# A change to a kernel

A Trainium2 kernel in raw Bass. Each change is traced through the code before it is run; then its result is given, and at the end why.

## The inputs

From the reference program:

~~~python
kernel_name = 'mk_vit_tower_postln_d2_tok_img256_r4_d77a67'
~~~

The reference program's inputs, by name, type and shape:

~~~text
x: float32 [8, 1, 1024, 64]
L0_tok_d_gamma_batched: float32 [1024, 1024]
L0_tok_Wq: float32 [64, 64]
L0_tok_bq: float32 [64]
L0_tok_Wk: float32 [64, 64]
L0_tok_bk: float32 [64]
L0_tok_Wv: float32 [64, 64]
L0_tok_bv: float32 [64]
L0_tok_Wo: float32 [64, 64]
L0_tok_bo: float32 [64]
L0_tok_prelu_a: float32 []
L0_attn_in_proj_w: float32 [256, 64]
L0_attn_conv_w: float32 [128, 1, 4]
L0_attn_conv_b: float32 [128]
L0_attn_sel_w: float32 [48, 128]
L0_attn_dt_w: float32 [128, 16]
L0_attn_dt_b: float32 [128]
L0_attn_A: float32 [128, 16]
L0_attn_D_param: float32 [128]
L0_attn_out_w: float32 [64, 128]
L0_ffn_gate_w: float32 [64, 16]
L0_ffn_gate_b: float32 [16]
L0_ffn_w1: float32 [16, 64, 128]
L0_ffn_w2: float32 [16, 64, 128]
L0_ffn_w3: float32 [16, 128, 64]
L1_attn_w_qkv: float32 [192, 64]
L1_attn_w_proj: float32 [64, 64]
L1_attn_b_proj: float32 [64]
L1_attn_rel_bias: float32 [127]
L1_ffn_route_id: int32 [64]
L1_ffn_Wi: float32 [128, 64]
L1_ffn_bi: float32 [128]
L1_ffn_Wr: float32 [2, 16, 128, 128]
L1_ffn_br: float32 [2, 16, 128]
L1_ffn_Ws: float32 [2, 1, 128, 128]
L1_ffn_bs: float32 [2, 1, 128]
L1_ffn_Wo: float32 [64, 128]
L1_ffn_bo: float32 [64]
~~~

## The kernel

This version passes the check below. Parts that the changes do not touch are left out, as marked.

~~~python
from contextlib import ExitStack
import numpy as np
import concourse.bass as bass
from concourse import mybir
F32 = mybir.dt.float32
BF16 = mybir.dt.bfloat16
I32 = mybir.dt.int32
ALU = mybir.AluOpType
ACT = mybir.ActivationFunctionType
AX = mybir.AxisListType
P = 128
B, T, D = 8, 1024, 64
PAIRS = B // 2
NT = T // P
CH = 512
NC = T // CH
E = 128
NS = 16
NX = 16
HID = 128
WS, H, HD = 64, 8, 8
NW = T // WS
LAYERS = 2
EPS = 1e-5
WCOL = HID + 1
PER = dict(
    x_loaded=16, w_routed=16 * LAYERS * 2 * NT, stored=16,
    q_ps=NC, k_ps=NC, vw_ps=2, qk_sb=2 * NC, vw_sb=2, scores=2 * NT, masked=2 * NT, retained=2 * NT,
    y_ready=2, yT_ps=2, h0_ready=2,
    xin_ps=2, xin_sb=2, z_ps=2, z_ready=2, conv_ready=2, xc_ready=2, sel_ps=2, dt_ps=2, sel_hi=2, sel_split=2,
# ... lines 31 to 37 stand in the diff
    proj_ps=NW // 2,
    f_in_ps=2, f0_ready=2, l0_ps=2, l1_ps=2, l0_first=1, l0_second=1, l1_first=1, l1_second=1, f_out_ps=1,
    r_ready=8, centred=8, squared=8, var_ps=8, ln_log=8, rstd=8, h_ready=8,
)
def build_tower(nc, i, out):
    with ExitStack() as ctx:
        def sb(name, shape, dt=F32):
            return ctx.enter_context(nc.sbuf_tensor(name, shape, dt))
        sem = {n: ctx.enter_context(nc.semaphore(n)) for n in PER}
        loaded = ctx.enter_context(nc.semaphore("loaded"))
# ... lines 48 to 53 stand in the diff
        dve_chain = ctx.enter_context(nc.semaphore("dve_chain"))
        act_chain = ctx.enter_context(nc.semaphore("act_chain"))
        pair_done = ctx.enter_context(nc.semaphore("pair_done"))
        decayT = sb("decayT", [P, NT, T])
        wq_bd = sb("wq_bd", [P, P])
        wk_bd = sb("wk_bd", [P, P])
        wvo_bd = sb("wvo_bd", [P, P])
        wvT = sb("wvT", [D, D])
        wo_tok = sb("wo_tok", [D, D])
        vec = sb("vec", [P, i["vec"].shape[1]])
        rows = sb("rows", [P, i["rows"].shape[1]])
        in_proj = sb("in_proj", [P, 2 * E])
        selT = sb("selT", [P, P])
        sel_dt = sb("sel_dt", [NS, E])
        dt_wT = sb("dt_wT", [NS, E])
# ... lines 69 to 76 stand in the diff
        av_bd = sb("av_bd", [P, P])
# ... lines 78 to 87 stand in the diff
        average = consts[:, 2 * P:3 * P]
        head_mask = consts[:, 3 * P:3 * P + H]
        order = consts[:, 3 * P + H:3 * P + H + NX]
        VEC = {n: k for k, n in enumerate(i["vec_names"])}
        def v(name, k=0):
            return vec[:, VEC[name] + k:VEC[name] + k + 1]
        vo_row = sb("vo_row", [P, P])
# ... lines 95 to 127 stand in the diff
        g1 = sb("g1", [P, NT * 2])
        g2 = sb("g2", [P, NT * 2])
        acc = y_tok
        vb = sb("vb", [P, NW, H // 2, 2, 2, HD + 1])
        qb = scratch[:, 8:10].rearrange("p a (w q) -> p (a w) q", q=P)
        rmax = sb("rmax", [P, 2, H])
        rsum = sb("rsum", [P, 2, H])
        ps = ctx.enter_context(nc.psum_tensor("ps", [P, 8, CH], F32))
        def banks(k, n=2):
            return ps[:, k:k + n, :].rearrange("p a b -> p (a b)")
# ... lines 138 to 140 left out
        def att_shift(w):
            return rs[:, (w % 2) * CH:(w % 2 + 1) * CH]
        def att_prob(w):
            return xc[:, 0, (w % 2) * CH:(w % 2 + 1) * CH]
        def att_probT(w):
            return zs[:, 0, (w % 2) * CH:(w % 2 + 1) * CH]
        def att_out(m):
            return xc[:, 1, (m % 2) * P:(m % 2 + 1) * P]
# ... lines 149 to 154 stand in the diff
            return scratch[:, 2 * l + g]
        def at(pair, name, n):
            return pair * PER[name] + n
        def link(e, chain, per_pair, pair, count, ins):
            count[0] += 1
            ins.then_inc(chain, 1)
# ... lines 161 to 192 stand in the diff
                for g in range(2):
                    for j in range(NT):
                        expert = sp.value_load(route[:, bass.ds(pair * (2 * NT) + (g * NT + j), 1)],
                                               min_val=0, max_val=NX - 1)
                        for l in range(LAYERS):
                            sp.dma_start(w_ring[:, l, g, j, :], table_dram[:, l, bass.ds(expert, 1), :])\
                              .then_inc(sem["w_routed"], 16)
                sp.wait_ge(sem["h_ready"], at(pair, "h_ready", 8))
                sp.dma_start(out[:, bass.ts(pair, T)], h[4][:, :]).then_inc(sem["stored"], 16)
# ... lines 202 to 236 stand in the diff
                    pool.wait_ge(sem["gated"], at(pair, "gated", k + 1))
                    if k >= 8:
                        pool.wait_ge(sem["summed"], at(pair, "summed", k - 7))
                    a = acc[:, 4 * c:4 * c + 4, g, :]
                    pool.tensor_tensor(a, a, gated_out(k), ALU.add).then_inc(sem["summed"], 1)
                for w in range(NW):
# ... lines 243 to 245 left out
                    pool.tensor_tensor(
                        att_shift(w).rearrange("p (a b) -> p a b", a=H),
                        att_bias(w).rearrange("p (a b) -> p a b", a=H),
                        rmax[:, w % 2, :].unsqueeze(2).to_broadcast([P, H, WS]),
# ... lines 250 to 256 stand in the diff
            pe.matmul(ps[:, 2, 0:E], sel_dt[:, :], dt_wT[:, :], start=True, stop=True).then_inc(fold_ps, 1)
            pe.wait_ge(fold_sb, 1)
            with pe.Fori(0, PAIRS) as pair:
                mm = pe.matmul
                def norm(k):
                    for c in range(NC):
                        cols = slice(c * CH, (c + 1) * CH)
                        pe.wait_ge(sem["r_ready"], at(pair, "r_ready", 2 * k + 2))
                        mm(ps[:, 4 + c, :], centre, res[:, cols], start=True, stop=True).then_inc(sem["centred"], 1)
                    for c in range(NC):
                        cols = slice(c * CH, (c + 1) * CH)
                        pe.wait_ge(sem["squared"], at(pair, "squared", 2 * k + c + 1))
                        mm(ps[:, 6 + c, :], average, sq[:, cols], start=True, stop=True).then_inc(sem["var_ps"], 1)
# ... lines 270 to 282 left out
                def scores(k):
                    g, s = divmod(k, NT)
                    half = slice(D * g, D * g + D)
                    pe.wait_ge(sem["qk_sb"], at(pair, "qk_sb", 2 * NC))
# ... lines 287 to 293 left out
                for k in range(2 * NT):
# ... lines 295 to 299 left out
                    for t in range(NT):
                        m = mm(ps[:, 4 + g, t * D:(t + 1) * D], scratch[:, k % 4, t * P:(t + 1) * P],
# ... lines 302 to 313 stand in the diff
                    if g:
                        pe.wait_ge(sem["xin_sb"], at(pair, "xin_sb", 1))
                    for c in range(NC):
                        m = mm(ps[:, c, :], in_proj[half, 0:E], h[0][half, c * CH:(c + 1) * CH], start=True, stop=True)
# ... lines 318 to 320 left out
                    for c in range(NC):
# ... lines 322 to 324 left out
                for g in range(2):
# ... lines 326 to 333 left out
                    for c in range(NC):
                        m = mm(ps[:, 6 + c, :], w_dt[:, :], xc[:, g, c * CH:(c + 1) * CH], start=True, stop=True)
                    m.then_inc(sem["dt_ps"], 1)
                def spread(k):
                    g, n = divmod(k, NS)
                    pe.wait_ge(sem["sel_split"], at(pair, "sel_split", 2))
                    pe.wait_ge(sem["z_ready"], at(pair, "z_ready", 2))
# ... lines 341 to 376 stand in the diff
                    m = mm(ps[:, 6, t * 2 * NX:(t + 1) * 2 * NX], h[1][:, t * P:(t + 1) * P], gate_bd[:, :],
                           start=True, stop=True)
                m.then_inc(sem["logit_ps"], 1)
# ... lines 380 to 392 stand in the diff
                    if k + 1 < 4 * NX:
                        hidden(k + 1)
                    pe.wait_ge(sem["hidden"], at(pair, "hidden", k + 1))
                    if k >= 2:
                        pe.wait_ge(sem["gated"], at(pair, "gated", k - 1))
                    for t in range(4):
                        m = mm(ps[:, 4 + k % 2, t * D:(t + 1) * D],
                               scratch[:, 3 + k % 3, t * P:(t + 1) * P], w3[:, e, :], start=True, stop=True)
                    m.then_inc(sem["expert_ps"], 1)
                pe.wait_ge(sem["summed"], at(pair, "summed", 4 * (NX - 1)))
# ... lines 403 to 407 left out
                pe.wait_ge(sem["h_ready"], at(pair, "h_ready", 4))
# ... lines 409 to 421 left out
                def att_scores(w):
                    pe.wait_ge(sem["q_blocks"], at(pair, "q_blocks", 2 * NC))
# ... lines 424 to 448 left out
                def att_out_turn(m_):
                    pe.wait_ge(sem["normed"], at(pair, "normed", 2 * m_ + 2))
                    pe.transpose(ps[:, 4 + m_ % 2, 3 * P:4 * P], att_out(m_), ident).then_inc(sem["outT_ps"], 1)
# ... lines 452 to 471 left out
                pe.wait_ge(sem["h_ready"], at(pair, "h_ready", 6))
                for g in range(2):
                    half = slice(D * g, D * g + D)
# ... lines 475 to 490 left out
                for g in range(2):
                    pe.wait_ge(sem["l1_first"], at(pair, "l1_first", 1))
                    pe.wait_ge(sem["l1_second"], at(pair, "l1_second", 1))
                    for c in range(NC):
                        m = mm(ps[D * g:D * g + D, c, :], foT[:, :], ffn_in(2, g)[:, c * CH:(c + 1) * CH],
                               start=True, stop=True)
                m.then_inc(sem["f_out_ps"], 1)
# ... lines 498 to 504 stand in the diff
            act.activation(wvo_bd[D:P, D:P], ps[D:P, 0, 0:D], ACT.Copy)
            for g in range(2):
                act.activation(vo_row[:, g * D:(g + 1) * D], ps[:, 1, 0:D], ACT.Copy)
            act.activation(w_dt[:, :], ps[:, 2, 0:E], ACT.Copy).then_inc(fold_sb, 1)
            with act.Fori(0, PAIRS) as pair:
                count[0] = 0
                def then(ins):
                    link(act, act_chain, per, pair, count, ins)
                def norm(k):
# ... lines 514 to 517 left out
                    for c in range(NC):
                        cols = slice(c * CH, (c + 1) * CH)
                        act.wait_ge(sem["var_ps"], at(pair, "var_ps", 2 * k + c + 1))
                        then(act.activation(rs[:, cols], ps[:, 6 + c, :], ACT.Ln, bias=v("eps")))
                        act.activation(rs[:, cols], rs[:, cols], ACT.Exp, scale=-0.5).then_inc(sem["rstd"], 1)
# ... lines 523 to 535 left out
                for g in range(2):
                    act.wait_ge(sem["xin_ps"], at(pair, "xin_ps", g + 1))
                    act.activation(xpad[:, g, 3:3 + T], banks(0), ACT.Copy).then_inc(sem["xin_sb"], 1)
                    act.wait_ge(sem["z_ps"], at(pair, "z_ps", g + 1))
                    act.activation(zs[:, g, :], banks(2), ACT.Silu).then_inc(sem["z_ready"], 1)
                for g in range(2):
                    act.wait_ge(sem["conv_ready"], at(pair, "conv_ready", g + 1))
                    act.activation(xc[:, g, :], scratch[:, g], ACT.Silu, bias=v("conv_b")).then_inc(sem["xc_ready"], 1)
# ... lines 544 to 549 stand in the diff
                    act.activation(scratch[:, 2 + g], scratch[:, 2 + g], ACT.Ln, bias=v("one")).then_inc(sem["dt_ln"], 1)
                act.wait_ge(sem["u_ready"], at(pair, "u_ready", 2))
                for k in range(2 * NS):
# ... lines 553 to 563 stand in the diff
                for k in range(4 * NX):
                    act.wait_ge(sem["hh_ps"], at(pair, "hh_ps", k + 1))
# ... lines 566 to 571 stand in the diff
                    for g in range(2):
                        half = slice(D * g, D * g + D)
                        act.activation(qb[half, NW // 2 * c:NW // 2 * (c + 1), D * g:D * g + WS],
                                       ps[half, c, :].rearrange("p (a b) -> p a b", b=WS), ACT.Copy,
                                       scale=float(HD) ** -0.5).then_inc(sem["q_blocks"], 1)
                act.wait_ge(sem["ak_ps"], at(pair, "ak_ps", 2))
                for hh in range(H):
                    act.activation(kb[:, :, hh, :], banks(2).rearrange("p (a b) -> p a b", b=WS), ACT.Copy,
                                   scale=head_mask[:, hh:hh + 1]).then_inc(sem["k_blocks"], 1)
                for s in range(NW + 4):
                    if s < NW:
# ... lines 583 to 585 left out
                        act.activation(att_prob(s), att_shift(s), ACT.Exp).then_inc(sem["att_exp"], 1)
                    if 0 <= s - 1 < NW:
# ... lines 588 to 591 left out
                        act.activation(att_probT(w), ps[:, 2 + w % 2, :], ACT.Copy).then_inc(sem["probT_sb"], 1)
# ... lines 593 to 600 left out
                for g in range(2):
                    act.wait_ge(sem["f_in_ps"], at(pair, "f_in_ps", g + 1))
                    act.activation(ffn_in(0, g), banks(2 * g), ACT.Relu, bias=v("bi")).then_inc(sem["f0_ready"], 1)
                for l in range(LAYERS):
                    act.wait_ge(sem["l0_ps" if l == 0 else "l1_ps"], at(pair, "l0_ps" if l == 0 else "l1_ps", 1))
                    for t in range(NT):
                        m = act.activation(ffn_in(l + 1, 0)[:, t * P:(t + 1) * P],
                                           ps[:, (4 if l == 0 else 0) + t // 4, (t % 4) * P:(t % 4 + 1) * P],
                                           ACT.Relu, bias=w_ring[:, l, 0, t, HID:HID + 1])
                    m.then_inc(sem["l0_first" if l == 0 else "l1_first"], 1)
                norm(3)
# ... lines 612 to 623 stand in the diff
                    link(dve, dve_chain, per, pair, count, ins)
                def norm(k):
                    for c in range(NC):
                        cols = slice(c * CH, (c + 1) * CH)
                        dve.wait_ge(sem["rstd"], at(pair, "rstd", 2 * k + c + 1))
                        m = dve.tensor_tensor(h[k + 1][:, cols], ps[:, 4 + c, :], rs[:, cols], ALU.mult)
                        m.then_inc(sem["h_ready"], 1)
                dve.wait_ge(pair_done, pair + 1)
                for c in range(2):
                    dve.wait_ge(sem["vw_ps"], at(pair, "vw_ps", c + 1))
                    dve.tensor_tensor(vw[:, 4 * c:4 * c + 4, :], ps[:, 6 + c, :].rearrange("p (a b) -> p a b", a=4),
# ... lines 635 to 645 stand in the diff
                    yn = y_neg[:, :, g, :]
                    then(dve.tensor_tensor(y, ps[:, 4 + g, :].rearrange("p (a b) -> p a b", a=NT),
                                           bo_row.unsqueeze(1).to_broadcast([P, NT, D]), ALU.add))
                    then(dve.tensor_scalar(yn, y, 0.0, v("prelu"), ALU.min, ALU.mult))
                    dve.scalar_tensor_tensor(out=y, in0=y, scalar=0.0, in1=yn, op0=ALU.max, op1=ALU.add)\
                       .then_inc(sem["y_ready"], 1)
                for g in range(2):
                    dve.wait_ge(sem["xin_sb"], at(pair, "xin_sb", g + 1))
# ... lines 654 to 661 left out
                for g in range(2):
                    dve.wait_ge(sem["sel_hi"], at(pair, "sel_hi", g + 1))
                    left = scratch[:, 6 + g]
# ... lines 665 to 669 left out
                    arg = scratch[:, 4 + g]
                    then(dve.tensor_scalar(arg, banks(6), v("dt_b"), None, ALU.add))
                    dve.scalar_tensor_tensor(out=scratch[:, 2 + g], in0=arg, scalar=-1.0, in1=arg,
                                             op0=ALU.mult, op1=ALU.min).then_inc(sem["dt_neg"], 1)
                for g in range(2):
                    dve.wait_ge(sem["dt_ln"], at(pair, "dt_ln", g + 1))
# ... lines 676 to 688 stand in the diff
                    g, n = divmod(k, NS)
                    if k + 1 < 2 * NS:
# ... lines 691 to 701 stand in the diff
                                                 in1=banks(6), op0=ALU.mult, op1=ALU.add).then_inc(sem["y_read"], 1)
                        dve.wait_ge(sem["y_read"], at(pair, "y_read", gg + 1))
                        dve.tensor_tensor(u[:, gg, :], xpad[:, gg, 3:3 + T], zs[:, gg, :], ALU.mult)\
                           .then_inc(sem["gated_y"], 1)
                for g in range(2):
                    half = slice(D * g, D * g + D)
# ... lines 708 to 713 stand in the diff
                    return t[:, :].unsqueeze(2).to_broadcast([P, G, NX])
                order_b = order.unsqueeze(1).to_broadcast([P, G, NX])
                then(dve.tensor_tensor(logits[:, :, :], ps[:, 6, 0:G * NX].rearrange("p (a b) -> p a b", a=G),
                                       gate_row.unsqueeze(1).to_broadcast([P, G, NX]), ALU.add))
                then(dve.tensor_reduce(m1[:, :], logits[:, :, :], AX.X, ALU.max))
                then(dve.tensor_tensor(hit[:, :, :], logits[:, :, :], wide(m1), ALU.is_equal))
                then(dve.tensor_tensor(hit[:, :, :], hit[:, :, :], order_b, ALU.mult))
                then(dve.tensor_reduce(mo[:, :], hit[:, :, :], AX.X, ALU.max))
# ... lines 722 to 726 left out
                dve.tensor_copy(g1[:, :], g2[:, :]).then_inc(sem["top_diff"], 1)
# ... lines 728 to 731 left out
                dve.wait_ge(sem["top_exp"], at(pair, "top_exp", 1))
# ... lines 733 to 739 left out
                def gate(k):
                    e, gc = divmod(k, 4)
                    g, c = divmod(gc, NC)
                    dve.wait_ge(sem["expert_ps"], at(pair, "expert_ps", k + 1))
                    if k >= 6:
                        dve.wait_ge(sem["summed"], at(pair, "summed", k - 5))
                    dve.tensor_tensor(gated_out(k) if e else acc[:, 4 * c:4 * c + 4, g, :],
                                      ps[:, 4 + k % 2, 0:4 * D].rearrange("p (a b) -> p a b", a=4),
                                      gates_v[:, 4 * c:4 * c + 4, g, e:e + 1].to_broadcast([P, 4, D]),
                                      ALU.mult).then_inc(sem["gated"], 1)
                for k in range(4 * NX):
                    dve.wait_ge(sem["silu_ready"], at(pair, "silu_ready", k + 1))
                    if k >= 3:
                        dve.wait_ge(sem["expert_ps"], at(pair, "expert_ps", k - 2))
                    dve.tensor_tensor(scratch[:, 3 + k % 3, 0:CH], scratch[:, k % 2, 0:CH], ps[:, 2 + k % 2, :],
                                      ALU.mult).then_inc(sem["hidden"], 1)
# ... lines 756 to 759 left out
                for c in range(NC):
                    cols = slice(c * CH, (c + 1) * CH)
                    dve.tensor_tensor(res[:, cols], h[1][:, cols], ps[:, c, :], ALU.add).then_inc(sem["r_ready"], 1)
                norm(1)
                dve.wait_ge(sem["h_ready"], at(pair, "h_ready", 4))
# ... lines 765 to 768 left out
                for a in range(2):
                    half = slice(D * a, D * a + D)
                    for g in range(2):
                        dve.tensor_copy(vb[half, :, :, g, a, 0:HD], av[half, :, g, :, :]).then_inc(sem["v_blocks"], 1)
                def att_norm(m_):
# ... lines 774 to 777 left out
                    for g in range(2):
                        half = slice(D * g, D * g + D)
# ... lines 780 to 782 left out
                    for g in range(2):
                        half = slice(D * g, D * g + D)
# ... lines 785 to 802 left out
                for c in range(NC):
                    cols = slice(c * CH, (c + 1) * CH)
                    dve.scalar_tensor_tensor(out=res[:, cols], in0=ps[:, 6 + c, :], scalar=v("b_proj"),
                                             in1=h[2][:, cols], op0=ALU.add, op1=ALU.add).then_inc(sem["r_ready"], 1)
                norm(2)
                for l in range(LAYERS):
                    dve.wait_ge(sem["l0_ps" if l == 0 else "l1_ps"], at(pair, "l0_ps" if l == 0 else "l1_ps", 2))
                    for t in range(NT):
                        m = dve.tensor_scalar(ffn_in(l + 1, 1)[:, t * P:(t + 1) * P],
                                              ps[:, (6 if l == 0 else 2) + t // 4, (t % 4) * P:(t % 4 + 1) * P],
                                              w_ring[:, l, 1, t, HID:HID + 1], 0.0, ALU.add, ALU.max)
                    m.then_inc(sem["l0_second" if l == 0 else "l1_second"], 1)
                dve.wait_ge(sem["f_out_ps"], at(pair, "f_out_ps", 1))
                for c in range(NC):
                    cols = slice(c * CH, (c + 1) * CH)
                    dve.scalar_tensor_tensor(out=res[:, cols], in0=ps[:, c, :], scalar=v("bo"),
                                             in1=h[3][:, cols], op0=ALU.add, op1=ALU.add).then_inc(sem["r_ready"], 1)
                norm(3)
# ... lines 821 to 829 stand in the diff
    import concourse.bacc as _bacc
    from concourse import mybir as _mybir
    from concourse.bass_utils import run_bass_kernel_spmd as _run
    a = {k: _np.asarray(x) for k, x in a.items()}
    f32 = _np.float32
    def col(x):
        x = x.reshape(-1)
# ... lines 837 to 848 left out
    windows = _np.lib.stride_tricks.sliding_window_view(a["L1_attn_rel_bias"], WS)[::-1]
    rows = _np.concatenate([
        _np.broadcast_to(a["L0_tok_bo"], (P, D)), _np.broadcast_to(a["L0_ffn_gate_b"], (P, NX)),
        _np.concatenate([windows, windows])], axis=1)
    part = _np.arange(P)
    same = (part[:, None] // D == part[None, :] // D).astype(f32)
    head = (part[:, None] % D // HD == _np.arange(H)[None, :]).astype(f32)
# ... lines 856 to 864 stand in the diff
    br = a["L1_ffn_br"].transpose(2, 0, 1)[..., None]
    arrays = dict(
        xT=a["x"].reshape(2, PAIRS, T, D).transpose(0, 3, 1, 2).reshape(P, PAIRS * T),
        decayT=a["L0_tok_d_gamma_batched"].T.reshape(NT, P, T).transpose(1, 0, 2),
        wq=a["L0_tok_Wq"], wk=a["L0_tok_Wk"], wvT=a["L0_tok_Wv"].T, wo_tok=a["L0_tok_Wo"],
# ... lines 870 to 876 stand in the diff
        .transpose(1, 0, 2).reshape(1, B * NT),
    )
    nc = _bacc.Bacc("TRN2", target_bir_lowering=False, num_devices=1)
    maps, ins = {}, {}
    for name, x in arrays.items():
        x = _np.ascontiguousarray(x)
        maps[f"in_{name}"] = x
        ins[name] = nc.dram_tensor(f"in_{name}", x.shape, _mybir.dt.from_np(x.dtype), kind="ExternalInput").ap()
# ... lines 885 to 890 left out
~~~

## The check

Each version is built for the chip and then run in the instruction-level simulator with its race detector on. The run must end, and the outputs must be finite and agree with the reference within bounds. A version can fail by a data race, a semaphore race, a deadlock, NaN or inf, wrong values, a read of memory that it has not written, or a refusal by the build. The simulator fills memory that was never written with NaN and refuses most reads of bytes that still belong to an earlier tile.

## Change 1, to the kernel above

~~~diff
--- before.py
+++ after.py
@@ -31,7 +31,7 @@
     dt_neg=2, dt_ln=2, dt_ready=2, u_ready=2,
     b_ps=2 * NS, c_ps=2 * NS, dA_ready=2 * NS, c_sb=2 * NS, dbu_ready=2 * NS, scanned=2 * NS, hc_ready=2 * NS,
     y_summed=2 * NS, y_read=2, gated_y=2, mamba_ps=2,
-    logit_ps=1, top_diff=1, top_exp=1, hh_ps=4 * NX, silu_ready=4 * NX, hidden=4 * NX, expert_ps=4 * NX,
+    logit_ps=1, x_split=1, top_diff=1, top_exp=1, hh_ps=4 * NX, silu_ready=4 * NX, hidden=4 * NX, expert_ps=4 * NX,
     gated=4 * NX, summed=4 * (NX - 1), moeT_ps=1,
     q_zero=2, aq_ps=NC, ak_ps=NC, av_ps=2, q_blocks=2 * NC, k_blocks=H, v_blocks=4, att_ps=NW, biased=NW, row_max=NW,
     shifted=NW, att_exp=NW, probT_ps=NW, probT_sb=NW, pv_ps=NW, normed=NW, outT_ps=NW // 2, outT_sb=NW // 2,
@@ -48,6 +48,12 @@
         zeroed = ctx.enter_context(nc.semaphore("zeroed"))
         fold_ps = ctx.enter_context(nc.semaphore("fold_ps"))
         fold_sb = ctx.enter_context(nc.semaphore("fold_sb"))
+        mix_loaded = ctx.enter_context(nc.semaphore("mix_loaded"))
+        decay_loaded = ctx.enter_context(nc.semaphore("decay_loaded"))
+        table_loaded = ctx.enter_context(nc.semaphore("table_loaded"))
+        w12_loaded = ctx.enter_context(nc.semaphore("w12_loaded"))
+        w12_split = ctx.enter_context(nc.semaphore("w12_split"))
+        padded = ctx.enter_context(nc.semaphore("padded"))
         table_stored = ctx.enter_context(nc.semaphore("table_stored"))
         shared_ready = ctx.enter_context(nc.semaphore("shared_ready"))
         table_ready = ctx.enter_context(nc.semaphore("table_ready"))
@@ -69,8 +75,9 @@
         w_dt = sb("w_dt", [P, E])
         out_wT = sb("out_wT", [P, D])
         gate_bd = sb("gate_bd", [P, 2 * NX])
-        w1 = sb("w1", [P, NX, HID])
-        w2 = sb("w2", [P, NX, HID])
+        w_a = sb("w_a", [P, 2, NX, HID], BF16)
+        w_b = sb("w_b", [P, 2, NX, HID], BF16)
+        w_c = [sb(f"w_c{g}", [P, 2, NX, HID], BF16) for g in range(2)]
         w3 = sb("w3", [P, NX, D])
         aq_bd = sb("aq_bd", [P, P])
         ak_bd = sb("ak_bd", [P, P])
@@ -78,10 +85,9 @@
         projT = sb("projT", [P, 2, D])
         fiT = sb("fiT", [P, HID])
         foT = sb("foT", [P, D])
-        wsT = sb("wsT", [P, LAYERS, HID])
         table_dram = nc.dram_tensor("routed_table", (P, LAYERS, NX, WCOL), F32, kind="Internal").ap()
         consts = sb("consts", [P, i["consts"].shape[1]])
-        pick = sb("pick", [P, 2 * NS, P], BF16)
+        pick = sb("pick", [P, 2 * NS], BF16)
         route = sb("route", [1, B * NT], I32)
         ident = consts[:, 0:P]
         centre = consts[:, P:2 * P]
@@ -95,33 +101,34 @@
         bo_row = rows[:, 0:D]
         gate_row = rows[:, D:D + NX]
         rel_row = rows[:, D + NX:D + NX + WS]
-        xT = sb("xT", [P, T])
+        bc = sb("bc", [P, 2, T], BF16)
+        xT = bc[:, :, :].bitcast(F32).rearrange("p a b -> p (a b)")
         even, odd = sb("h_even", [P, T]), sb("h_odd", [P, T])
         h = [even, odd, even, odd, even]
-        res = sb("res", [P, T])
-        sq = sb("sq", [P, T])
-        rs = sb("rs", [P, T])
-        y_tok = sb("y_tok", [P, NT, 2, D])
+        work = sb("work", [P, 4 * T + 32])
+        res, sq, rs = [work[:, k * T:(k + 1) * T] for k in range(3)]
+        y_tok = work[:, 3 * T:4 * T].rearrange("p (t g d) -> p t g d", t=NT, g=2)
         xpad = sb("xpad", [P, 2, T + 3])
         xc = sb("xc", [P, 2, T])
         zs = sb("zs", [P, 2, T])
-        bc = sb("bc", [P, 2, T], BF16)
         steps = sb("steps", [P, LAYERS * 2 * NT * WCOL])
         dt = steps[:, 0:2 * T].rearrange("p (g t) -> p g t", g=2)
         u = steps[:, 2 * T:4 * T].rearrange("p (g t) -> p g t", g=2)
-        scratch = sb("scratch", [P, 10, T])
+        scratch = sb("scratch", [P, 12, T])
         qk = dt
         vw = xc[:, 0, :].rearrange("p (a b) -> p a b", a=NT)
         y_neg = zs[:, 0, :].rearrange("p (t g d) -> p t g d", t=NT, g=2)
         w_ring = steps[:, :].rearrange("p (l g t c) -> p l g t c", l=LAYERS, g=2, t=NT)
-        table = scratch[:, 0:5].rearrange("p a b -> p (a b)")[:, 0:LAYERS * NX * WCOL]\
-            .rearrange("p (l e c) -> p l e c", l=LAYERS, e=NX)
-        logits = sb("logits", [P, NT * 2, NX])
-        logits2 = sb("logits2", [P, NT * 2, NX])
-        hit = sb("hit", [P, NT * 2, NX])
-        pick1 = sb("pick1", [P, NT * 2, NX])
-        pick2 = sb("pick2", [P, NT * 2, NX])
-        gates = sb("gates", [P, NT * 2, NX])
+        table = work[:, 0:LAYERS * NX * WCOL].rearrange("p (l e c) -> p l e c", l=LAYERS, e=NX)
+        wsT = scratch[:, 6, 0:LAYERS * HID].rearrange("p (l c) -> p l c", l=LAYERS)
+        w12 = [u, scratch[:, 8:10]]
+        x_a = xc[:, 0, :].bitcast(BF16).rearrange("p (g t) -> p g t", g=2)
+        x_b = xc[:, 1, :].bitcast(BF16).rearrange("p (g t) -> p g t", g=2)
+        x_part = zs[:, 0, :].bitcast(BF16).rearrange("p (k t) -> p k t", k=2)
+        x_left = zs[:, 1, :]
+        logits, logits2, hit, pick1, pick2, gates = [
+            scratch[:, 8 + k // 4, (k % 4) * 256:(k % 4 + 1) * 256].rearrange("p (g e) -> p g e", e=NX)
+            for k in range(6)]
         m1 = sb("m1", [P, NT * 2])
         m2 = sb("m2", [P, NT * 2])
         mo = sb("mo", [P, NT * 2])
@@ -149,6 +156,16 @@
         def att_outT(m):
             return zs[:, 1, (m % 2) * P:(m % 2 + 1) * P]
         kb = scratch[:, 0:8].rearrange("p a (w h k) -> p (a w) h k", w=2, h=H)
+        def dA_slot(k):
+            return scratch[:, k % 2]
+        def dbu_slot(k):
+            return scratch[:, 2 + k % 2]
+        def c_slot(k):
+            return scratch[:, 4 + k % 2]
+        def hs_slot(k):
+            return scratch[:, 6 + k % 3]
+        def hc_slot(k):
+            return scratch[:, 9 + k % 3]
         def gated_out(k):
             return scratch[:, 6 + k % 2, 0:4 * D].rearrange("p (a b) -> p a b", a=4)
         def ffn_in(l, g):
@@ -161,32 +178,31 @@
             e.wait_ge(chain, pair * per_pair + count[0])
         @block.sync
         def _(sp):
-            n = 0
-            sp.wait_ge(zeroed, 5)
+            sp.wait_ge(zeroed, 1)
+            for dst, src in [(wq_bd[0:D, 0:D], i["wq"]), (wq_bd[D:P, D:P], i["wq"]),
+                             (wk_bd[0:D, 0:D], i["wk"]), (wk_bd[D:P, D:P], i["wk"]),
+                             (vec[:, :], i["vec"]), (rows[:, :], i["rows"]),
+                             (wvT[:, :], i["wvT"]), (wo_tok[:, :], i["wo_tok"]),
+                             (sel_dt[:, :], i["sel_dt"]), (dt_wT[:, :], i["dt_wT"])]:
+                sp.dma_start(dst, src).then_inc(mix_loaded, 16)
+            for s in range(NT):
+                sp.dma_start(decayT[:, s, :], i["decayT"][:, s, :]).then_inc(decay_loaded, 16)
             for dst, src in [
-                (decayT[:, :, :], i["decayT"]), (wvT[:, :], i["wvT"]), (wo_tok[:, :], i["wo_tok"]),
-                (wq_bd[0:D, 0:D], i["wq"]), (wq_bd[D:P, D:P], i["wq"]),
-                (wk_bd[0:D, 0:D], i["wk"]), (wk_bd[D:P, D:P], i["wk"]),
-                (vec[:, :], i["vec"]), (rows[:, :], i["rows"]), (consts[:, :], i["consts"]),
-                (pick[:, :, :], i["pick"]), (in_proj[0:D, :], i["in_projT"]), (in_proj[D:P, :], i["in_projT"]),
-                (selT[:, :], i["selT"]), (sel_dt[:, :], i["sel_dt"]), (dt_wT[:, :], i["dt_wT"]),
-                (out_wT[:, :], i["out_wT"]),
+                (in_proj[0:D, :], i["in_projT"]), (in_proj[D:P, :], i["in_projT"]), (selT[:, :], i["selT"]),
+                (pick[:, :], i["pick"]), (out_wT[:, :], i["out_wT"]), (w3[:, :, :], i["w3"]),
+                (foT[:, :], i["foT"]), (fiT[0:D, :], i["fiT"]), (fiT[D:P, :], i["fiT"]),
                 (gate_bd[0:D, 0:NX], i["gate_w"]), (gate_bd[D:P, NX:2 * NX], i["gate_w"]),
-                (w1[0:D], i["w1"]), (w1[D:P], i["w1"]), (w2[0:D], i["w2"]), (w2[D:P], i["w2"]), (w3[:, :, :], i["w3"]),
                 (aq_bd[0:D, 0:D], i["aqT"]), (aq_bd[D:P, D:P], i["aqT"]),
                 (ak_bd[0:D, 0:D], i["akT"]), (ak_bd[D:P, D:P], i["akT"]),
                 (av_bd[0:D, 0:D], i["avT"]), (av_bd[D:P, D:P], i["avT"]),
-                (projT[0:D, 0, :], i["projT"]), (projT[D:P, 1, :], i["projT"]),
-                (fiT[0:D, :], i["fiT"]), (fiT[D:P, :], i["fiT"]), (foT[:, :], i["foT"]), (wsT[:, :, :], i["wsT"]),
-                (table, i["table"]), (route[:, :], i["route"]),
+                (projT[0:D, 0, :], i["projT"]), (projT[D:P, 1, :], i["projT"]), (route[:, :], i["route"]),
             ]:
                 sp.dma_start(dst, src).then_inc(loaded, 16)
-                n += 1
-            assert n == LOADS
-            sp.wait_ge(table_ready, 1 + LAYERS)
+            sp.wait_ge(table_ready, LAYERS)
             sp.dma_start(table_dram, table).then_inc(table_stored, 16)
             with sp.Fori(0, PAIRS) as pair:
                 sp.wait_ge(pair_done, pair + 1)
+                sp.wait_ge(mix_loaded, 16 * MIX_LOADS)
                 sp.dma_start(xT[:, :], i["xT"][:, bass.ts(pair, T)]).then_inc(sem["x_loaded"], 16)
                 sp.wait_ge(table_stored, 16)
                 sp.wait_ge(sem["h_ready"], at(pair, "h_ready", 2))
@@ -202,35 +218,52 @@
             sp.wait_ge(sem["stored"], 16 * PAIRS)
         @block.gpsimd
         def _(pool):
-            for tile in (wq_bd, wk_bd):
-                pool.memset(tile[:, :], 0.0).then_inc(zeroed, 1)
+            pool.memset(wq_bd[:, :], 0.0)
+            pool.memset(wk_bd[:, :], 0.0)
             pool.memset(gate_bd[:, :], 0.0)
             pool.memset(aq_bd[:, :], 0.0)
             pool.memset(ak_bd[:, :], 0.0)
-            pool.memset(av_bd[:, :], 0.0).then_inc(zeroed, 1)
+            pool.memset(av_bd[:, :], 0.0)
+            pool.memset(projT[:, :, :], 0.0)
             pool.memset(wvo_bd[:, :], 0.0).then_inc(zeroed, 1)
-            pool.memset(projT[:, :, :], 0.0).then_inc(zeroed, 1)
             pool.memset(vb[:, :, :, :, :, :], 0.0)
-            pool.memset(xpad[:, :, :], 0.0).then_inc(table_ready, 1)
-            pool.wait_ge(loaded, 16 * LOADS)
+            pool.memset(xpad[:, :, :], 0.0).then_inc(padded, 1)
+            pool.wait_ge(table_loaded, 16 * 3)
             for l in range(LAYERS):
-                both = wsT[:, l, :]
-                pool.tensor_tensor(both, both, ident, ALU.add).then_inc(shared_ready, 1)
+                pool.tensor_tensor(wsT[:, l, :], wsT[:, l, :], ident, ALU.add).then_inc(shared_ready, 1)
+            pool.wait_ge(mix_loaded, 16 * MIX_LOADS)
             pool.wait_ge(shared_ready, LAYERS)
             for l in range(LAYERS):
                 t = table[:, l, :, 0:HID]
                 pool.tensor_tensor(t, t, wsT[:, l, :].unsqueeze(1).to_broadcast([P, NX, HID]), ALU.add)
                 t = table[:, l, :, HID]
                 pool.tensor_scalar(t, t, v("bs", l), None, ALU.add).then_inc(table_ready, 1)
+            pool.wait_ge(table_ready, LAYERS)
+            pool.wait_ge(w12_loaded, 16 * 4)
+            for m in range(2):
+                w = w12[m].rearrange("p a b -> p (a b)").rearrange("p (e c) -> p e c", e=NX)
+                left = scratch[:, 10:12].rearrange("p a b -> p (a b)").rearrange("p (e c) -> p e c", e=NX)
+                pool.tensor_scalar(w_a[:, m], w, 1.0, 1.0, ALU.mult, ALU.mult).then_inc(w12_split, 1)
+                pool.wait_ge(w12_split, 5 * m + 1)
+                pool.tensor_tensor(left, w, w_a[:, m], ALU.subtract).then_inc(w12_split, 1)
+                pool.wait_ge(w12_split, 5 * m + 2)
+                pool.tensor_scalar(w_b[:, m], left, 1.0, 1.0, ALU.mult, ALU.mult).then_inc(w12_split, 1)
+                pool.wait_ge(w12_split, 5 * m + 3)
+                pool.tensor_tensor(w_c[0][0:D, m], left[0:D], w_b[0:D, m], ALU.subtract)
+                pool.tensor_scalar(w_c[1][0:D, m], w_a[0:D, m], 1.0, 1.0, ALU.mult, ALU.mult).then_inc(w12_split, 1)
+                pool.wait_ge(w12_split, 5 * m + 4)
+                pool.tensor_tensor(w_c[1][D:P, m], left[D:P], w_b[D:P, m], ALU.subtract)
+                pool.tensor_scalar(w_c[0][D:P, m], w_a[D:P, m], 1.0, 1.0, ALU.mult, ALU.mult).then_inc(w12_split, 1)
+                pool.wait_ge(w12_split, 5 * m + 5)
             with pool.Fori(0, PAIRS) as pair:
                 for g in range(2):
                     for n in range(NS):
                         k = g * NS + n
                         pool.wait_ge(sem["scanned"], at(pair, "scanned", k + 1))
                         pool.wait_ge(sem["c_sb"], at(pair, "c_sb", k + 1))
-                        if k >= 2:
-                            pool.wait_ge(sem["y_summed"], at(pair, "y_summed", k - 1))
-                        pool.tensor_tensor(scratch[:, 8 + k % 2], scratch[:, 6 + k % 2], scratch[:, 2 + k % 2],
+                        if k >= 3:
+                            pool.wait_ge(sem["y_summed"], at(pair, "y_summed", k - 2))
+                        pool.tensor_tensor(hc_slot(k), hs_slot(k), c_slot(k),
                                            ALU.mult).then_inc(sem["hc_ready"], 1)
                 for k in range(4, 4 * NX):
                     g, c = divmod(k % 4, NC)
@@ -250,7 +283,7 @@
                         ALU.subtract).then_inc(sem["shifted"], 1)
         @block.tensor
         def _(pe):
-            pe.wait_ge(loaded, 16 * LOADS)
+            pe.wait_ge(mix_loaded, 16 * MIX_LOADS)
             pe.matmul(ps[0:D, 0, 0:D], wvT[:, :], wo_tok[:, :], start=True, stop=True)
             pe.matmul(ps[D:P, 0, 0:D], wvT[:, :], wo_tok[:, :], start=True, stop=True)
             pe.matmul(ps[:, 1, 0:D], v("bv")[0:D].to_broadcast([D, P]), wo_tok[:, :], start=True, stop=True)
@@ -302,12 +335,14 @@
                                vw[:, s, D * g:D * g + D], start=(s == 0 and t == 0), stop=(s == NT - 1),
                                skip_group_check=True)
                     m.then_inc(sem["retained"], 1)
+                pe.wait_ge(table_loaded, 16 * 3)
                 for t in range(NT):
                     pe.wait_ge(sem["y_ready"], at(pair, "y_ready", 2))
                     m = pe.transpose(ps[:, 6 + t // 4, (t % 4) * P:(t % 4 + 1) * P],
                                      y_tok[:, t, :, :].rearrange("p a b -> p (a b)"), ident)
                     if t % 4 == 3:
                         m.then_inc(sem["yT_ps"], 1)
+                pe.wait_ge(loaded, 16 * LOADS)
                 for g in range(2):
                     half = slice(D * g, D * g + D)
                     pe.wait_ge(sem["h0_ready"], at(pair, "h0_ready", 2))
@@ -341,36 +376,41 @@
                     if k:
                         pe.wait_ge(sem["dbu_ready"], at(pair, "dbu_ready", k))
                     for c in range(NC):
-                        m = mm(ps[:, 2 + c, :], pick[:, n, :], bc[:, g, c * CH:(c + 1) * CH], start=True, stop=True)
+                        m = mm(ps[:, 2 + c, :], pick[:, n:n + 1].to_broadcast([P, P]), bc[:, g, c * CH:(c + 1) * CH], start=True, stop=True)
                     m.then_inc(sem["b_ps"], 1)
                     if k:
                         pe.wait_ge(sem["c_sb"], at(pair, "c_sb", k))
                     for c in range(NC):
-                        m = mm(ps[:, 4 + c, :], pick[:, NS + n, :], bc[:, g, c * CH:(c + 1) * CH],
+                        m = mm(ps[:, 4 + c, :], pick[:, NS + n:NS + n + 1].to_broadcast([P, P]), bc[:, g, c * CH:(c + 1) * CH],
                                start=True, stop=True)
                     m.then_inc(sem["c_ps"], 1)
-                spread(0)
-                for k in range(2 * NS):
+                def sum_states(k):
                     g, n = divmod(k, NS)
-                    if k + 1 < 2 * NS:
-                        spread(k + 1)
                     pe.wait_ge(sem["hc_ready"], at(pair, "hc_ready", k + 1))
                     if n == 0:
                         pe.wait_ge(sem["dt_neg"], at(pair, "dt_neg", 2))
                         if g:
                             pe.wait_ge(sem["y_read"], at(pair, "y_read", 1))
                     for c in range(NC):
-                        m = mm(ps[:, 6 + c, :], ident, scratch[:, 8 + k % 2, c * CH:(c + 1) * CH],
+                        m = mm(ps[:, 6 + c, :], ident, hc_slot(k)[:, c * CH:(c + 1) * CH],
                                start=(n == 0), stop=(n == NS - 1))
                     m.then_inc(sem["y_summed"], 1)
-                    if k in (NS + 2, 2 * NS - 1):
-                        gg = k // (2 * NS - 1)
-                        pe.wait_ge(sem["gated_y"], at(pair, "gated_y", gg + 1))
-                        pe.wait_ge(sem["xin_sb"], at(pair, "xin_sb", 2))
-                        for c in range(NC):
-                            m = mm(ps[D * gg:D * gg + D, c, :], out_wT[:, :], u[:, gg, c * CH:(c + 1) * CH],
-                                   start=True, stop=True)
-                        m.then_inc(sem["mamba_ps"], 1)
+                def project(g):
+                    pe.wait_ge(sem["gated_y"], at(pair, "gated_y", g + 1))
+                    pe.wait_ge(sem["xin_sb"], at(pair, "xin_sb", 2))
+                    for c in range(NC):
+                        m = mm(ps[D * g:D * g + D, c, :], out_wT[:, :], u[:, g, c * CH:(c + 1) * CH],
+                               start=True, stop=True)
+                    m.then_inc(sem["mamba_ps"], 1)
+                LAG = 2
+                for k in range(2 * NS + LAG):
+                    if k < 2 * NS:
+                        spread(k)
+                    if k >= LAG:
+                        sum_states(k - LAG)
+                    if k == NS + 4:
+                        project(0)
+                project(1)
                 norm(0)
                 pe.wait_ge(sem["h_ready"], at(pair, "h_ready", 2))
                 for t in range(NT):
@@ -380,13 +420,16 @@
                 def hidden(k):
                     e, gc = divmod(k, 4)
                     g, c = divmod(gc, NC)
-                    half = slice(D * g, D * g + D)
                     if k >= 2:
                         pe.wait_ge(sem["hidden"], at(pair, "hidden", k - 1))
                     cols = slice(c * CH, (c + 1) * CH)
-                    mm(ps[:, k % 2, :], w1[half, e, :], h[1][half, cols], start=True, stop=True)
-                    mm(ps[:, 2 + k % 2, :], w2[half, e, :], h[1][half, cols], start=True, stop=True)\
-                        .then_inc(sem["hh_ps"], 1)
+                    for m in range(2):
+                        for part, (w, x) in enumerate(((w_a, x_a), (w_b, x_a), (w_c[g], x_b))):
+                            last = mm(ps[:, 2 * m + k % 2, :], w[:, m, e, :], x[:, g, cols],
+                                      start=(part == 0), stop=(part == 2))
+                    last.then_inc(sem["hh_ps"], 1)
+                pe.wait_ge(w12_split, 10)
+                pe.wait_ge(sem["x_split"], at(pair, "x_split", 1))
                 hidden(0)
                 for k in range(4 * NX):
                     e = k // 4
@@ -498,7 +541,11 @@
                 norm(3)
         @block.scalar
         def _(act):
-            act.wait_ge(loaded, 16 * LOADS)
+            for dst, src in [(consts[:, :], i["consts"]), (wsT, i["wsT"]), (table, i["table"])]:
+                act.dma_start(dst, src).then_inc(table_loaded, 16)
+            for m, name in enumerate(("w1", "w2")):
+                for a in range(2):
+                    act.dma_start(w12[m][D * a:D * a + D], i[name]).then_inc(w12_loaded, 16)
             act.wait_ge(fold_ps, 1)
             count, per = [0], ACT_CHAIN
             act.activation(wvo_bd[0:D, 0:D], ps[0:D, 0, 0:D], ACT.Copy)
@@ -544,6 +591,7 @@
                 for g in range(2):
                     act.wait_ge(sem["sel_ps"], at(pair, "sel_ps", g + 1))
                     act.activation(bc[:, g, :], banks(4), ACT.Copy).then_inc(sem["sel_hi"], 1)
+                act.preload_act_table_set("natural_log_exp_and_others")
                 for g in range(2):
                     act.wait_ge(sem["dt_neg"], at(pair, "dt_neg", g + 1))
                     then(act.activation(scratch[:, 2 + g], scratch[:, 2 + g], ACT.Exp))
@@ -553,11 +601,11 @@
                     g, n = divmod(k, NS)
                     if k >= 2:
                         act.wait_ge(sem["scanned"], at(pair, "scanned", k - 1))
-                    act.activation(scratch[:, k % 2], dt[:, g, :], ACT.Exp, scale=v("A", n)).then_inc(sem["dA_ready"], 1)
+                    act.activation(dA_slot(k), dt[:, g, :], ACT.Exp, scale=v("A", n)).then_inc(sem["dA_ready"], 1)
                     act.wait_ge(sem["c_ps"], at(pair, "c_ps", k + 1))
                     if k >= 2:
                         act.wait_ge(sem["hc_ready"], at(pair, "hc_ready", k - 1))
-                    act.activation(scratch[:, 2 + k % 2], banks(4), ACT.Copy).then_inc(sem["c_sb"], 1)
+                    act.activation(c_slot(k), banks(4), ACT.Copy).then_inc(sem["c_sb"], 1)
                 norm(0)
                 act.wait_ge(sem["top_diff"], at(pair, "top_diff", 1))
                 act.activation(g2[:, :], g2[:, :], ACT.Exp).then_inc(sem["top_exp"], 1)
@@ -566,6 +614,7 @@
                     if k >= 2:
                         act.wait_ge(sem["hidden"], at(pair, "hidden", k - 1))
                     act.activation(scratch[:, k % 2, 0:CH], ps[:, k % 2, :], ACT.Silu).then_inc(sem["silu_ready"], 1)
+                act.preload_act_table_set("natural_log_exp_and_others")
                 norm(1)
                 for c in range(NC):
                     act.wait_ge(sem["aq_ps"], at(pair, "aq_ps", c + 1))
@@ -612,12 +661,11 @@
                 assert count[0] == per, count[0]
         @block.vector
         def _(dve):
-            dve.wait_ge(loaded, 16 * LOADS)
-            dve.wait_ge(table_ready, 1 + LAYERS)
+            dve.wait_ge(padded, 1)
             for a in range(2):
                 dve.memset(vb[D * a:D * a + D, :, :, :, a, HD:HD + 1], 1.0)
-            dve.wait_ge(table_stored, 16)
             dve.memset(m1[:, :], 0.0).then_inc(pair_done, 1)
+            dve.wait_ge(mix_loaded, 16 * MIX_LOADS)
             with dve.Fori(0, PAIRS) as pair:
                 count, per = [0], DVE_CHAIN
                 def then(ins):
@@ -635,11 +683,13 @@
                                       vo_row[:, :].unsqueeze(1).to_broadcast([P, 4, P]), ALU.add)\
                        .then_inc(sem["vw_sb"], 1)
                 for k in range(2 * NT):
+                    dve.wait_ge(decay_loaded, 16 * (min(k, NT - 1) + 1))
                     dve.wait_ge(sem["scores"], at(pair, "scores", k + 1))
                     if k >= 4:
                         dve.wait_ge(sem["retained"], at(pair, "retained", k - 3))
                     dve.tensor_tensor(scratch[:, k % 4], banks(2 * (k % 2)), decayT[:, k % NT, :], ALU.mult)\
                        .then_inc(sem["masked"], 1)
+                dve.wait_ge(table_stored, 16)
                 for g in range(2):
                     dve.wait_ge(sem["retained"], at(pair, "retained", (g + 1) * NT))
                     y = y_tok[:, :, g, :]
@@ -676,13 +726,14 @@
                     dve.scalar_tensor_tensor(out=dt[:, g, :], in0=scratch[:, 4 + g], scalar=0.0, in1=scratch[:, 2 + g],
                                              op0=ALU.max, op1=ALU.add).then_inc(sem["dt_ready"], 1)
                     dve.wait_ge(sem["dt_ready"], at(pair, "dt_ready", g + 1))
+                    dve.wait_ge(w12_split, 10)
                     dve.tensor_tensor(u[:, g, :], dt[:, g, :], xc[:, g, :], ALU.mult).then_inc(sem["u_ready"], 1)
                 dve.wait_ge(sem["u_ready"], at(pair, "u_ready", 2))
                 def drive(k):
                     dve.wait_ge(sem["b_ps"], at(pair, "b_ps", k + 1))
                     if k >= 2:
                         dve.wait_ge(sem["scanned"], at(pair, "scanned", k - 1))
-                    dve.tensor_tensor(scratch[:, 4 + k % 2], u[:, k // NS, :], banks(2), ALU.mult)\
+                    dve.tensor_tensor(dbu_slot(k), u[:, k // NS, :], banks(2), ALU.mult)\
                        .then_inc(sem["dbu_ready"], 1)
                 drive(0)
                 for k in range(2 * NS):
@@ -691,11 +742,11 @@
                         drive(k + 1)
                     dve.wait_ge(sem["dA_ready"], at(pair, "dA_ready", k + 1))
                     dve.wait_ge(sem["dbu_ready"], at(pair, "dbu_ready", k + 1))
-                    if k >= 2:
-                        dve.wait_ge(sem["hc_ready"], at(pair, "hc_ready", k - 1))
-                    dve.tensor_tensor_scan(scratch[:, 6 + k % 2], scratch[:, k % 2], scratch[:, 4 + k % 2], 0.0,
+                    if k >= 3:
+                        dve.wait_ge(sem["hc_ready"], at(pair, "hc_ready", k - 2))
+                    dve.tensor_tensor_scan(hs_slot(k), dA_slot(k), dbu_slot(k), 0.0,
                                            ALU.mult, ALU.add).then_inc(sem["scanned"], 1)
-                    if k in (NS, 2 * NS - 1):
+                    if k in (NS + 1, 2 * NS - 1):
                         gg = k // (2 * NS - 1)
                         dve.wait_ge(sem["y_summed"], at(pair, "y_summed", (gg + 1) * NS))
                         dve.scalar_tensor_tensor(out=xpad[:, gg, 3:3 + T], in0=xc[:, gg, :], scalar=v("D"),
@@ -708,6 +759,17 @@
                     dve.wait_ge(sem["mamba_ps"], at(pair, "mamba_ps", g + 1))
                     dve.tensor_tensor(res[half, :], h[0][half, :], banks(0)[half], ALU.add).then_inc(sem["r_ready"], 1)
                 norm(0)
+                dve.wait_ge(sem["h_ready"], at(pair, "h_ready", 2))
+                then(dve.tensor_copy(x_part[:, 0, :], h[1][:, :]))
+                then(dve.tensor_tensor(x_left, h[1][:, :], x_part[:, 0, :], ALU.subtract))
+                then(dve.tensor_copy(x_part[:, 1, :], x_left))
+                for g in range(2):
+                    own, other = slice(D * g, D * g + D), slice(D * (1 - g), D * (1 - g) + D)
+                    dve.tensor_copy(x_a[own, g, :], x_part[own, 0, :])
+                    dve.tensor_copy(x_b[own, g, :], x_part[own, 0, :])
+                    dve.tensor_copy(x_a[other, g, :], x_part[own, 1, :])
+                    m = dve.tensor_tensor(x_b[other, g, :], x_left[own], x_part[own, 1, :], ALU.subtract)
+                m.then_inc(sem["x_split"], 1)
                 dve.wait_ge(sem["logit_ps"], at(pair, "logit_ps", 1))
                 G = NT * 2
                 def wide(t):
@@ -821,9 +883,10 @@
                 dve.wait_ge(sem["stored"], at(pair, "stored", 16))
                 dve.memset(m1[:, :], 0.0).then_inc(pair_done, 1)
                 assert count[0] == per, count[0]
-LOADS = 38
+MIX_LOADS = 10
+LOADS = 20
 ACT_CHAIN = 10
-DVE_CHAIN = 43
+DVE_CHAIN = 46
 def kernel(**a):
     import ml_dtypes
     import numpy as _np
@@ -856,9 +919,9 @@
     consts = _np.concatenate([
         _np.eye(P, dtype=f32), _np.eye(P, dtype=f32) - same / D, same / D, head,
         _np.broadcast_to(NX - _np.arange(NX, dtype=f32), (P, NX))], axis=1)
-    pick = _np.zeros((P, 2 * NS, P), ml_dtypes.bfloat16)
+    pick = _np.zeros((P, 2 * NS), ml_dtypes.bfloat16)
     for q in (0, 2, 3):
-        pick[32 * q + _np.arange(2 * NS), _np.arange(2 * NS), :] = 1
+        pick[32 * q + _np.arange(2 * NS), _np.arange(2 * NS)] = 1
     sel = a["L0_attn_sel_w"]
     qkv = a["L1_attn_w_qkv"]
     wr = a["L1_ffn_Wr"].transpose(3, 0, 1, 2)
@@ -870,7 +933,8 @@
         vec=_np.concatenate(columns, axis=1), rows=rows, consts=consts, pick=pick,
         in_projT=a["L0_attn_in_proj_w"].T, selT=_np.concatenate([sel[NS:]] * 4).T, sel_dt=sel[:NS],
         dt_wT=a["L0_attn_dt_w"].T, out_wT=a["L0_attn_out_w"].T, gate_w=a["L0_ffn_gate_w"],
-        w1=a["L0_ffn_w1"].transpose(1, 0, 2), w2=a["L0_ffn_w2"].transpose(1, 0, 2), w3=a["L0_ffn_w3"].transpose(1, 0, 2),
+        w1=a["L0_ffn_w1"].transpose(1, 0, 2).reshape(D, 2, T), w2=a["L0_ffn_w2"].transpose(1, 0, 2).reshape(D, 2, T),
+        w3=a["L0_ffn_w3"].transpose(1, 0, 2),
         aqT=qkv[0:D].T, akT=qkv[D:2 * D].T, avT=qkv[2 * D:3 * D].T, projT=a["L1_attn_w_proj"].T,
         fiT=a["L1_ffn_Wi"].T, foT=a["L1_ffn_Wo"].T, wsT=a["L1_ffn_Ws"].reshape(LAYERS, HID, HID).transpose(2, 0, 1),
         table=_np.concatenate([wr, br], axis=3), route=a["L1_ffn_route_id"].reshape(2, PAIRS, NT)
~~~

### Trace

1. The diff, in order.
- PER gains `x_split=1`; six new plain semaphores appear.
- `w1`, `w2` become bf16 `w_a`, `w_b`, `w_c[g]`; `wsT` moves to `scratch[:, 6]`; `pick` shrinks to [P, 32].
- `xT` becomes an F32 view of `bc`; `res`, `sq`, `rs`, `y_tok` become slices of `work`; `table` moves to `work`; `scratch` grows to 12 slots; the gate tiles move into `scratch[:, 8:10]`; `x_a`, `x_b`, `x_part`, `x_left` lie over `xc`, `zs`.
- Slot functions for the scan are renumbered, hs and hc with three slots.
- sync splits its loads; Activation issues seven loads; Pool splits w1/w2.
- PE: broadcast `pick`, `sum_states` lagging by 2, three bf16 matmuls per hidden half.
- Vector: `decay_loaded` waits, `table_stored` moved, x split; DVE_CHAIN 43 to 46.

2. Load counts. The mix list has 10 entries: four wq/wk, vec, rows, wvT, wo_tok, sel_dt, dt_wT; `MIX_LOADS = 10`. The second list: in_proj 2, selT, pick, out_wT, w3 give 6; foT, fiT 2 give 9; gate_bd 2 give 11; aq, ak, av 6 give 17; projT 2 give 19; route 20. `LOADS = 20` agrees. table_loaded counts consts, wsT, table: 3. w12_loaded counts 2 × 2 = 4. DVE chain: three new `then` calls give 46, agreeing.

3. Space. Removed, in bytes per partition: w1, w2 16384; wsT 1024; pick 8192; xT 4096; six gate tiles 6 × 1024 = 6144; scratch 40960. Total with res, sq, rs, y_tok 16384 is 93184. Added: w_a 2·16·128·2 = 8192, w_b 8192, w_c 16384, pick 64, work 16512, scratch 49152. Total 98496. Growth is 5312 bytes. The total: decayT 32768; wq, wk, wvo, selT, av, aq, ak, vo_row 8 × 512 = 4096; wvT, wo_tok 512; in_proj 1024; sel_dt, dt_wT, w_dt 1536; out_wT 256; gate_bd 128; w3 4096; projT 512, fiT 512, foT 256; consts (384+8+16)·4 = 1632; rows 576; route 256; bc 4096; even, odd 8192; work 16512; xpad 8216; xc, zs 16384; steps 32·129·4 = 16512; scratch 49152; w splits 32768; vb 16·4·2·2·9·4 = 9216; m1, m2, mo, g1, g2 about 320; rmax, rsum 128; vec below 300; left-out tiles unknown. The sum is near 210000. The skill's SBUF page gives 224 KiB less 16 KiB scratch, about 208 KiB. That is close, so bytes matter.

4. Adding in order: 32768 + 4096 = 36864; +512 = 37376; +1024 = 38400; +1536 = 39936; +256 = 40192; +128 = 40320; +4096 = 44416; +1280 = 45696; +1632 = 47328; +576 = 47904; +256 = 48160; +4096 = 52256; +64 pick = 52320; +8192 = 60512; +16512 = 77024; +8216 = 85240; +16384 = 101624; +16512 = 118136; +49152 = 167288; +32768 = 200056; +9216 = 209272; +448 = 209720; +vec about 200 = 209920. About 3000 bytes remain. Every large tile used in the printed code is in the list (qb, kb, ffn_in, qk, vw, av are views or, for `av`, unprinted). The left-out lines after `g2` are few; `gates_v`, `av` and `centre` look like views. The space fits on the printed names.

5. Overlay of table. `LAYERS * NX * WCOL` = 2·16·129 = 4128 = 4T + 32, the width of `work`. So table covers res, sq, rs, y_tok. The first writer of any of these in pair 0 is `y_tok`, after `dve.wait_ge(table_stored, 16)`. res and sq come later and are ordered by that chain. `rs` before y: Activation's norm is later. Does the store read a finished table? `sp.wait_ge(table_ready, LAYERS)` counts increments on the tensor_scalar only, and the preceding tensor_tensor on cols 0..HID is unincremented; this existed before. Pool is in order, and the table tensor_tensor precedes. The same pairing stands in the passing kernel with table_ready 1 + LAYERS, and completion on each core is in program order.

6. wsT sits in scratch slot 6. Who writes slot 6 first? masked uses slots 0–3. The conv writes `scratch[:, g]`, left uses 6+g, in `left = scratch[:, 6 + g]` after sel_hi. Vector has passed table_stored, which follows table_ready, which follows the wsT reads. Ordered.

7. w12[0] = `u` (steps 2T..4T), w12[1] = scratch 8:10; left = scratch 10:12. Loaded by Activation as `w12[m][64a:64a+64]`, shape [64, 2, T] against `reshape(D, 2, T)`. Does anything write steps' upper half before the split? `qk = dt` uses only 0:2T. u is first written after `dve.wait_ge(w12_split, 10)`. hc slots 9–11 and hs 6–8 follow u_ready through scan. w_ring DMA follows h_ready. Ordered. Five increments per m: w_a, left, w_b, w_c[1] low, w_c[0] high. 10 in all.

8. Pool operands in the split. w_c[0][0:D] = c part; w_c[1][0:D] = a part; w_c[1][D:P] = c part; w_c[0][D:P] = a part. On the Vector side: x_a[own] = hi, x_a[other] = mid; x_b[own] = hi, x_b[other] = low. Rows of w_a: both halves hold a. Part 1: w_a·x_a = a·hi + a·mid. Part 2: w_b·x_a = b·hi + b·mid. Part 3, g=0: own low half c·hi, other a·low. g=1: own is the high half: c·hi, low half a·low. Six products: correct. In own/other, `x_a[other, g] ← x_part[own, 1]` shifts partitions 64, a Vector output at another quadrant; single input, or two inputs both at own for the subtract. Legal.

9. x_split increments only on the last of eight instructions. Are earlier ones complete? Vector queue is strict FIFO with a drain, and the increment fires on the last completion; the printed `centred`-style idiom elsewhere relies on this. Does x_part slot 1 get waited on? `then(...)` calls `link`, whose last line waits on the chain. Closed. x_left and x_part overlay zs; zs's last reader is the gated_y tensor_tensor on Vector, and Vector has since waited for `mamba_ps`, which PE gives only after waiting for `gated_y`; xc readers: y_read on Vector, which Vector waits for, matmuls dt_ps earlier. Activation's writes precede. Closed; later users att_prob write xc after h_ready 4.

10. `xT` over `bc`: xT loaded after pair_done; readers are q/k/v matmuls (left-out). Line 33 declares `h0_ready`, whose writer is transposed y. bc is written by Activation after sel_ps, far downstream of the projections. For pair 1, DMA waits pair_done. Closed. Bitcast [P,2,T] bf16 to F32 gives [P,2,512], flattened 1024.

11. `xT` load waits for mix_loaded; PE's q matmuls waits x_loaded. vec for Activation: it lost `wait loaded`. Activation's reads of vec come behind the fold copies after fold_ps, which PE gives after mix_loaded. Closed. wvo_bd memset: its zeroed increment comes last of Pool's first batch, and Activation is behind mix_loaded. sync's zeroed 1 rides on the eighth memset, covering the same-core earlier ones.

12. Scan slots. dA 0–1, dbu 2–3, c 4–5, hs 6–8, hc 9–11. c_slot first write k=0: prior content `arg = scratch[:, 4+g]`, read by Vector before u_ready 2, awaited. dbu slots 2–3 held dt_ln results, read before u_ready. hs slot reuse: k ≥ 3 waits hc_ready k−2, i.e. hc(k−3). hc: waits y_summed k−2, i.e. sum(k−3). dA: scanned k−1. All exact.

13. Deadlock check for the lag. PE at trip k issues spread(k), needing dbu_ready k and c_sb k, then sum(k−2). c_sb(k−1) needs hc_ready(k−3+1), which needs y_summed(k−6 or so). Vector at k = 17 waits y_summed 16: sum(15) is at PE trip 17, after spread(17), needing dbu_ready 17 (drive(16), done at Vector k=15) and c_sb 17 (hc 15). drive(18) precedes the wait at Vector k=17, needing b_ps 19, spread(18), on PE trip 18.

14. That is the tight place: at Vector k=17, `drive(k + 1)` waits b_ps 19. PE trip 17: spread(17), sum(15); trip 18: spread(18)'s b matmul needs dbu_ready 18 = drive(17), done at Vector k=16. Fires, then c needs c_sb 18, Activation k=17, needing hc_ready 16: scan 15. Then sum(16) at g=1, n=0 waits y_read 1: Vector after scan 17 with y_summed 16 already met. No cycle. project(0) at k=20 needs gated_y 1, met; it writes banks 0–1, idle. At the end, k=31 waits y_summed 32; sum(31) at trip 33 needs hc 32, scan 31 done first. Closed.

15. pick broadcast as stationary: [P,1] with step 0 to [P,P], the same form as the printed `v("bv")[0:D].to_broadcast([D, P])` operand. FWL bounds include step 0. bf16 matmul with three-pass accumulation into F32 PSUM: banks 2m + k%2, separate per group, start on part 0. Bank 2 + k%2 reuse waits hidden k−1, which follows silu too.

16. Gate tiles in scratch 8–9, read by Vector; during experts scratch 0–1, 3–5, 6–7 are used. hc readers finished before. `gates` = slot 9 quarter 1, kept until the gate ends; qb in 8:10 is written by Activation after norm(1), behind gating. qb zeroing (`q_zero`) sits in left-out lines, as does its engine; before the change scratch 8–9 was free of gates during experts. Its printed position is unknown; lines 756 to 759, after the gate loop, or 728 to 731, are candidates. If zeroing came between the write of `gates` and its last read it would destroy `gates`; q_zero=2 is counted per pair and no line shows its place.

17. decay wait: `16·(min(k,7)+1)` on one semaphore with eight DMAs in flight. The skill's DMA page warns that intermediate values do not show which DMA has landed: at 16, increments from later DMAs can fill the count. DMA 1's early engines can supply increments while DMA 0 is unfinished. So `decay_loaded` ≥ 16 alone does not order the read of decayT[:, 0, :] after its DMA. All eight are issued back to back on sync with no wait between. Taken alone, at k=0 the wait for 16 is meetable by different DMAs' increments; only 128 at k=7 is their total. The other load semaphores await their full totals: mix 160, table 48, w12 64, loaded 320.

18. Forecast: the partial waits on `decay_loaded` are certain on every schedule as a wait that different increments can meet, a semaphore race by the race detector's terms, with an accompanying unordered read of decayT. Earlier waits on sync's total counts are sound. The remaining doubt is whether the detector treats one queue's DMAs as ordered; the skill states completion is not FIFO per issuing engine. The second doubt is the unseen q_zero writer.

Verdict before the run: it fails with a semaphore race (chance of passing: 17 in 100).

### Result

The version passed the check.

## Why change 1 passed

A near version failed with a data race:

~~~text
RaceCondition: Single-core race (core 0)
WRITE(steps) without proper synchronization with prior op READ(steps) which is Pool instruction #23, but this WRITE is only synchronized with Pool instructions through #21.
Prior Instruction I-545 :  PL TensorTensor wait:S[w12_split]>=1 out=[dt.float32@scratch_set+10240:[[12288, 128], [1, 2048]]] in=[dt.float32@steps_set+2048:[[4128, 128], [1, 2048]], dt.bfloat16@w_a_set:[[4096, 128], [1, 2048]]] op=AluOpType.subtract  update:S[w12_split]++1
[cut]
~~~

From that version to this one:

~~~diff
--- before.py
+++ after.py
@@ -727,4 +727,5 @@
                                              op0=ALU.max, op1=ALU.add).then_inc(sem["dt_ready"], 1)
                     dve.wait_ge(sem["dt_ready"], at(pair, "dt_ready", g + 1))
+                    dve.wait_ge(w12_split, 10)
                     dve.tensor_tensor(u[:, g, :], dt[:, g, :], xc[:, g, :], ALU.mult).then_inc(sem["u_ready"], 1)
                 dve.wait_ge(sem["u_ready"], at(pair, "u_ready", 2))
~~~

The tightest place is the staging of w1 in memory that the scan later uses. `w12 = [u, scratch[:, 8:10]]` puts it in the upper half of `steps`. Pool reads it there for `w_a` and again in `pool.tensor_tensor(left, w, w_a[:, m], ALU.subtract)`, while Vector overwrites the same bytes with `dve.tensor_tensor(u[:, g, :], dt[:, g, :], xc[:, g, :], ALU.mult)`. `dt_ready` orders Vector against itself only.

`dve.wait_ge(w12_split, 10)` orders the two. Each `m` gives five increments, so 10 means both splits are finished, reads of `scratch[:, 8:10]` included.

The near version lacks only that line. Its message names I-545, reading float32 at `steps_set+2048`, 2048 elements. That is `steps[:, 2 * T:4 * T]`, which is `u`, and the output at `scratch_set+10240` is slot 10, so I-545 is the `left` subtract for m = 0. The WRITE was ordered with Pool only through #21, likely by way of `dve.wait_ge(table_stored, 16)`, and I-545 is #23.

The rule, from the message: a write must be ordered after each earlier read of the same bytes, whatever time normally separates them. In later pairs the count stays at 10, so the wait passes at once.

The trace in hindsight. Step 7 closed the real risk with the right line. Steps 17 and 18 lost the forecast. They took `dve.wait_ge(decay_loaded, 16 * (min(k, NT - 1) + 1))` from the DMA page's chip hazard straight to a detector failure, "certain on every schedule", though step 18 itself doubted whether the detector orders one queue's DMAs. No printed message supported that step. What is printed is eight DMAs from `sp` alone, issued in `s` order with 16 each, and Vector waiting in the same order. The run shows that the check accepts this here, likely because Vector has first waited for `vw_ps`, which PE gives only after `x_loaded`, the full count of a load that `sp` issues behind all eight.

That settles nothing about the chip. The page says completion is not FIFO per issuing engine and that a shared semaphore can pass early, but also that each engine's increment lands only after every earlier write from that engine; the `x_loaded` load is behind the eight on all 16 engines, so here the partial counts should do no harm (not run on a chip).

Step 13's "k−6 or so" is exact when read as a trip: Activation's trip k−1 needs Pool's trip k−3, which waits for a `y_summed` count of k−5, given by `sum_states(k − 6)`. Step 9 cites the wrong idiom: `centred` is incremented by every matmul, while `m.then_inc(sem["l0_second" if l == 0 else "l1_second"], 1)` is a printed Vector case of one increment on the last instruction. Step 10's line number is wrong too: `h0_ready=2` stands in the line `y_ready=2, yT_ps=2, h0_ready=2,`, which is line 29 of the kernel, not 33.

To carry over. When load staging is laid over a buffer that another engine later writes, check that the writer waits for the last staging read. Before forecasting a fault from partial waits on a shared DMA semaphore, check whether the waiting engine is already ordered after those DMAs, as Vector is here through `vw_ps` and `x_loaded`.
